# A change to a kernel

A Trainium2 kernel in raw Bass. Each change is traced through the code before it is run; then its result is given, and at the end why.

## The inputs

From the reference program:

~~~python
kernel_name = 'mk_xattn_ffn_d1_seqx_r8_5ba744'
~~~

The reference program's inputs, by name, type and shape:

~~~text
x: float32 [16, 256, 128]
ctx_768: float32 [16, 1601, 96]
L0_xattn_Wq: float32 [128, 1024]
L0_xattn_Wk: float32 [96, 1024]
L0_xattn_Wv: float32 [96, 1024]
L0_xattn_Wo: float32 [1024, 128]
L0_xattn_bo: float32 [128]
L0_ffn_router_weight: float32 [32, 128]
L0_ffn_router_bias: float32 [32]
L0_ffn_gate_w: float32 [32, 64, 128]
L0_ffn_up_w: float32 [32, 64, 128]
L0_ffn_down_w: float32 [32, 128, 64]
L0_ffn_shared_gate_w: float32 [128, 128]
L0_ffn_shared_up_w: float32 [128, 128]
L0_ffn_shared_down_w: float32 [128, 128]
~~~

## The kernel

This version passes the check below. Parts that the changes do not touch are left out, as marked.

~~~python
from contextlib import ExitStack
import concourse.bass as bass
from concourse import mybir
ALU = mybir.AluOpType
ACT = mybir.ActivationFunctionType
AX = mybir.AxisListType
F32 = mybir.dt.float32
F32R = mybir.dt.float32r
P = 128
BANK = 512
TOP_K, N_EGROUP, TOPK_EGROUP, ROUTE_SCALE = 4, 4, 2, 2.5
EPS = 1e-5
BIG = 1e30
def xattn_moe(nc, x, ctx_keys, ctx_turned, last_keys, attn_w, bo, router_wT, router_b, moe_w, w_rows, r_rows, out):
    T, D = x.shape[1], x.shape[2]
    B, DC, KEYS = ctx_turned.shape
    NC = KEYS - 1
    NQ = T * P // B
    DH, H = 64, 16
    E = router_wT.shape[1]
    NP = moe_w.shape[1]
    SCALE = float(DH) ** -0.5
    assert D == P and NQ == 2 * P and E == 32 and NP == E // 2 + 1
    GH = 4
    GQ = GH * NQ
    NGB = H // GH
    NG = B * NGB
    FULL = NC // P
    TAIL = NC - FULL * P
    S = FULL + 1
    MAXW = NC // 4
    NT = GQ // P
    NM = 4 * NT
    NCH = T // 4
    OW = DC + 1
    assert TAIL == P // 2 and NC % 4 == 0
    stack = ExitStack()
    with stack:
        def sb(where, name, shape, dt=F32):
            return where.enter_context(nc.sbuf_tensor(name, shape, dt))
        def sem(name):
            return stack.enter_context(nc.semaphore(name))
# ... lines 43 to 110 left out
            A_raw = sb(early, "A_raw", [P, NGB, 3, P])
        p_full = sb(att, "p_full", [P, 2, GQ])
        p_hi = sb(att, "p_hi", [P, 4, GQ], F32R)
# ... lines 114 to 130 left out
        st = stack.enter_context(nc.psum_tensor("st", [P, 2, 2, BANK], F32))
        op = stack.enter_context(nc.psum_tensor("op", [P, 2, BANK], F32))
        side = stack.enter_context(nc.psum_tensor("side", [P, 2, BANK], F32))
# ... lines 134 to 153 left out
        s_ab = sem("weight_products_made")
        s_abk = sem("weight_products_kept")
        s_Al = sem("A_lo_of_the_first_heads_kept")
        s_Ap = sem("A_lo_of_other_heads_kept")
        s_ch = sem("first_context_hi_kept")
        s_mx = sem("first_maxima_scores_made")
        s_mxd = sem("first_maxima_scores_used")
        s_fill = sem("side_job_made")
        s_drain = sem("side_job_used")
# ... lines 163 to 182 left out
        s_ex = sem("probabilities_made")
        s_lo = sem("probabilities_lo_kept")
        s_lo_pool = sem("probabilities_lo_kept_by_pool")
        s_pv = sem("output_accumulated")
        s_oe = sem("output_kept")
        s_rc = sem("denominators_inverted")
        s_wh = sem("moe_weights_hi_kept")
# ... lines 190 to 207 left out
        PLACES = {2: ("MM", "MM"), 3: ("MM", "M"), 4: ("MM", "MM"), 5: ("MM", "M"), 6: ("M", "MM"),
                  7: ("MM", "MM"), 8: ("MM", "MM"), 9: ("MM", "MM"), 10: ("MM", "M"), 11: ("", "T"),
                  12: ("", "", "ZQQ")}
        EXTRA = {1: {3: "V", 5: "U"}, 2: {5: "L", 3: "N"}, 3: {5: "R"}}
        KINDS = "MULNRZVTQ"
        JOBS0 = 6
        J0_X, J0_Q, J0_Q1, J0_T = 0, 1, 3, 5
        def places(g):
            i = g % NGB
            drop = {0: "Z", 1: "V", NG - 2: "LQ", NG - 1: "MTQ"}.get(g, "")
            at = {t: (ab[0], ab[1] + EXTRA.get(i, {}).get(t, ""), *ab[2:]) for t, ab in PLACES.items()}
            return {t: tuple("".join(o for o in part if o not in drop) for part in ab) for t, ab in at.items()}
        order = ["".join("".join(parts) for parts in places(g).values()) for g in range(NG)]
        first_job = [JOBS0 + sum(len(o) for o in order[:g]) for g in range(NG + 1)]
        JOBS_END = first_job[NG]
        def jobs_at(g):
            return {kind: [first_job[g] + j for j, o in enumerate(order[g]) if o == kind] for kind in KINDS}
        def turns(body):
            for b in range(B):
                for i in range(NGB):
                    body(b, i, b * NGB + i)
        def bank(j):
            return side[:, j % 2, :]
        HALF = 6
        def tile_of(s):
            return s if s < HALF else FULL if s == HALF else s - 1
        def step_of(tile):
            return tile if tile < HALF else tile + 1
        def rows(s):
            return TAIL if s == HALF else P
        DT = DC // 3
        def stacked(tile, n, banks):
            return [(tile[:, n, 0:2, 0:DC], banks[:, :, 0:DC]),
                    (tile[:, n, 2, 0:DC], banks[:, 0, DC:2 * DC]),
                    (tile[:, n, :, DC:P], banks[:, 1, DC:2 * DC].rearrange("p (k m) -> p k m", k=3))]
        def unstacked(tile, where, k):
            last = slice(3 * NQ, GQ)
            if k == 0:
                return [(tile[0:DC, 0:BANK], where[0:DC, :]),
                        (tile[0:DT, last], where[DC:P, 0:NQ]),
                        (tile[DT:2 * DT, last], where[DC:P, NQ:BANK])]
            return [(tile[0:DC, BANK:3 * NQ], where[0:DC, 0:NQ]),
                    (tile[2 * DT:DC, last], where[DC:P, 0:NQ])]
        POOL_STEPS = (3, 5, 7, 9, 12)
        DVE_STEPS = tuple(s for s in range(S) if s not in POOL_STEPS)
        def slot(s):
            return 3 if s == HALF else tile_of(s) % 3
        def wait_rest(eng, g, s):
            if s < 0:
                g, s = g - 1, s + S
            if g >= 0:
                mine, done = (POOL_STEPS, s_lo_pool) if s in POOL_STEPS else (DVE_STEPS, s_lo)
                eng.wait_ge(done, g * len(mine) + mine.index(s) + 1)
        PIECES = (slice(0, 3), slice(3, 6), slice(6, 9), slice(9, 13))
        def hslot(g):
            return g % 4
        block = stack.enter_context(nc.Block())
        @block.sync
        def _(sp):
# ... lines 267 to 278 left out
            def load_context(batch, pieces_split):
                sp.wait_ge(s_v, pieces_split)
                sp.dma_start(keys_tur[:, :], ctx_turned[batch]).then_inc(s_tur, 16)
                sp.dma_start(keys_nat[:, :, :], ctx_keys[batch]).then_inc(s_nat, 16)
            def send_max_row(used, slot):
                sp.wait_ge(s_drain, used)
                sp.dma_start(qT_hi[slot][DC:OW, :].bitcast(F32).rearrange("o (a b) -> o a b", b=P),
                             m_row[:, :].bitcast(F32)).then_inc(s_ml, 16)
            def send_denominators(g):
                sp.wait_ge(s_el, g + 1)
                sp.dma_start(den[:, 1, :], e_row[:, g % 2, :].rearrange("a (c d) -> a c d", d=16)).then_inc(s_dl, 16)
                sp.wait_ge(s_oe, g + 1)
                sp.dma_start(den[:, 0, :], oT[DC:OW, :].rearrange("o (a b) -> o a b", b=16)).then_inc(s_dl, 16)
            def spread_inverted(g):
                sp.wait_ge(s_rc, 2 * g + 2)
                sp.dma_start(r_rows[g % 2].rearrange("(a b) -> a b", b=16), inverse[:, :]).then_inc(s_rd, 16)
                sp.wait_ge(s_rd, 16 * (g + 1))
                sp.wait_ge(s_on, g)
                sp.dma_start(r_rep[:, :], r_rows[g % 2:g % 2 + 1, :].to_broadcast([DC, GQ])).then_inc(s_rr, 16)
            send_max_row(J0_T + 1, 0)
            load_context(1, NGB)
            def load_moe_weights(part, lo, hi):
                sp.dma_start(gud_raw[:, lo:hi, :, :], moe_w[:, lo:hi, :, :]).then_inc(s_mw[part], 16)
            def store_routing(batch):
                sp.wait_ge(s_rw, batch + 1)
                c, first = batch // 2, batch % 2 * 2 * P
                for run in range(4):
                    rows = w_rows[c, :, first:first + 2 * P].rearrange("e (t r j) -> e t r j", t=2, r=4)
                    sp.dma_start(rows[:, :, run, :],
                                 w_turned[run * E:(run + 1) * E, batch % 2, :].rearrange("e (t j) -> e t j", t=2)).then_inc(s_wd, 16)
            def spread_routing(c, part):
                if part == 0:
                    sp.wait_ge(s_wd, 128 * (c + 1))
                for half in range(2):
                    rows = w_rows[c, 8 * part + half:8 * part + 8:2, :].rearrange("(o e) t -> o e t", o=1)
                    sp.dma_start(w_rep[part][half * DH:(half + 1) * DH, :, :],
                                 rows.to_broadcast([DH, 4, BANK])).then_inc(s_wb[part], 16)
            def body(b, i, g):
                if g:
                    send_denominators(g - 1)
                    spread_inverted(g - 1)
                if i == NGB - 1 and b < B - 2:
                    load_context(b + 2, NGB * (b + 2))
                if g == NG - NGB:
                    sp.wait_ge(s_v, NG)
                    sp.wait_ge(s_oe, NG - 4)
                    load_moe_weights(0, 0, 4)
                    load_moe_weights(1, 4, 10)
                    load_moe_weights(2, 10, 16)
                if g == NG - 1:
                    sp.wait_ge(s_qk, (NG - 1) * S)
                    load_moe_weights(3, 16, NP)
                else:
                    send_max_row(jobs_at(g)["T"][0] + 1, (i + 1) % 2)
                    if i == NGB - 1 and b >= 2:
                        store_routing(b - 2)
            def store_output(c):
                sp.wait_ge(s_fin, c + 1)
                sp.dma_start(out[:, c * 4:c * 4 + 4, :], x1[:, c * 4 + 2:c * 4 + 6, :]).then_inc(s_out, 16)
# ... lines 338 to 344 left out
            for c in range(NCH - 1):
                for part in range(4):
                    sp.wait_ge(s_gm, c * (NP - 1) + 4 * (part + 1))
                    spread_routing(c + 1, part)
                    if part == 0 and c:
                        store_output(c - 1)
                if c == 2:
# ... lines 352 to 357 left out
        def _(pool):
            steps = [0]
            def link(ins):
                steps[0] += 1
                ins.then_inc(s_plink, 1)
                pool.wait_ge(s_plink, steps[0])
            def deviations(count, which):
                pool.wait_ge(s_var, count)
                pool.tensor_tensor(rstd[:, which], var_eps[:, which], power[:, which], ALU.pow).then_inc(s_rstd, 1)
# ... lines 367 to 391 left out
            def shift_turned(cols):
                return pool.tensor_scalar(keys_tur[:, cols], keys_tur[:, cols], keys_tur[:, NC:KEYS], None, ALU.subtract)
            def shift_values(tiles):
                n = tiles.stop - tiles.start
                return pool.tensor_tensor(keys_nat[:, tiles, :], keys_nat[:, tiles, :],
                                          keys_nat[:, S:S + 1, :].to_broadcast([P, n, DC]), ALU.subtract)
            def turned_lo(half, cols):
                full = slice(cols.start, min(cols.stop, FULL * P))
                pool.tensor_tensor(cT_lo[half][:, full], keys_tur[:, full],
                                   cT_hi[half][0:DC, full].bitcast(F32), ALU.subtract)
                if cols.stop == NC:
                    pool.tensor_tensor(cT_hi[half][0:DC, NC:NC + TAIL], keys_tur[:, FULL * P:NC],
                                       cT_hi[half][0:DC, FULL * P:NC].bitcast(F32), ALU.subtract)
            def values_lo(half, tiles):
                return pool.tensor_tensor(v_lo[half][:, tiles, 0:DC], keys_nat[:, tiles, :],
                                          v_hi[half][:, tiles, 0:DC].bitcast(F32), ALU.subtract)
# ... lines 408 to 411 left out
            shift_values(slice(0, S)).then_inc(s_ss, 1)
            pool.wait_ge(s_abk, 1)
            pool.tensor_tensor(A_lo[:, 1, :, :], A_raw[:, 1, :, :], A_hi[:, 1, :, :].bitcast(F32),
                               ALU.subtract).then_inc(s_Ap, 1)
            pool.wait_ge(s_ss, 1)
            pool.tensor_copy(v_hi[0][:, :, 0:DC], keys_nat[:, 0:S, :]).then_inc(s_sh, 1)
            pool.wait_ge(s_sh, 1)
            values_lo(0, slice(0, S)).then_inc(s_v, NGB)
            for c in (2, 3):
                pool.wait_ge(s_abk, c)
                pool.tensor_tensor(A_lo[:, c, :, :], A_raw[:, c, :, :], A_hi[:, c, :, :].bitcast(F32),
                                   ALU.subtract).then_inc(s_Ap, 1)
            def piece_shifted(b, i, g):
                if i == 0:
                    pool.wait_ge(s_nat, 16 * (b + 2))
                    pool.wait_ge(s_tur, 16 * (b + 2))
                shift_turned(slice(i * MAXW, (i + 1) * MAXW))
                shift_values(PIECES[i]).then_inc(s_ss, 1)
            def piece_hi(b, i, g):
                other, cols = (b + 1) % 2, slice(i * MAXW, (i + 1) * MAXW)
                pool.wait_ge(s_ss, g + 2)
                if i == 0 and g:
                    pool.wait_ge(s_oe, g)
                pool.tensor_copy(cT_hi[other][0:DC, cols], keys_tur[:, cols])
                pool.tensor_copy(v_hi[other][:, PIECES[i], 0:DC], keys_nat[:, PIECES[i], :]).then_inc(s_sh, 1)
            def piece_lo(b, i, g):
                pool.wait_ge(s_sh, g + 2)
                turned_lo((b + 1) % 2, slice(i * MAXW, (i + 1) * MAXW))
                values_lo((b + 1) % 2, PIECES[i]).then_inc(s_v, 1)
            def x2_rest(c):
                pool.wait_ge(s_xxh, c + 1)
                pool.tensor_tensor(x2_lo[:, c % 2, :], x2T[:, c * BANK:(c + 1) * BANK],
                                   x2_hi[:, c % 2, :].bitcast(F32), ALU.subtract).then_inc(s_xxl, 1)
            def body(b, i, g):
                for s in POOL_STEPS:
                    pool.wait_ge(s_ex, g * S + s + 1)
                    pool.tensor_tensor(p_lo[:, slot(s), :], p_full[:, (g * S + s) % 2, :],
                                       p_hi[:, slot(s), :].bitcast(F32), ALU.subtract).then_inc(s_lo_pool, 1)
                    if s == 12 and i == 1:
                        deviations(b + 2, slice(0, 4))
                    if s == 9 and g == 0:
                        pool.tensor_copy(B_hi[:, :, :, :], B_raw[:, :, :, :]).then_inc(s_Bh, 1)
                    if s == 9 and g == 1:
                        pool.wait_ge(s_bs, 1)
                        pool.wait_ge(s_Bh, 1)
                        pool.tensor_tensor(B_lo[:, :, :, :], B_raw[:, :, :, :], B_hi[:, :, :, :].bitcast(F32),
                                           ALU.subtract).then_inc(s_Bl, 1)
                    if b < B - 1 and s < 9:
                        {3: piece_shifted, 5: piece_hi, 7: piece_lo}[s](b, i, g)
                    elif g == NG - 1 and s == 7:
                        x2_rest(0)
            turns(body)
            for c in range(NCH):
                for q in range(NP):
                    g = c * NP + q
                    pool.wait_ge(s_hh, g + 1)
                    pool.tensor_tensor(h_lo[:, hslot(g), :], hid[:, hslot(g), :], h_hi[:, hslot(g), :].bitcast(F32),
                                       ALU.subtract).then_inc(s_hl, 1)
                    if c == 1 and q == 10:
                        deviations(B + 2, slice(2, 4))
                    if q == 9 and c + 1 < NCH:
                        x2_rest(c + 1)
        @block.tensor
        def _(pe):
            pe.wait_ge(s_id, 1)
            def turn_tokens(where, count, first):
                pe.wait_ge(s_xn, count)
                for t in range(2):
                    mm = pe.transpose(where[:, t * P:(t + 1) * P], xn[:, first + t, :], ident[:, :])
                mm.then_inc(s_fill, 1)
            def route_logits(where):
                for t in range(2):
                    mm = pe.matmul(where[:, t * E:(t + 1) * E], x2f[:, t * P:(t + 1) * P], rwT[:, :],
                                   start=True, stop=True)
                mm.then_inc(s_fill, 1)
            def multiply_weights(c, banks):
                k = c % 2
                for j in range(2):
                    r = slice(j * DH, (j + 1) * DH)
                    pe.matmul(banks[:, j, k * DC:(k + 1) * DC], aw[r, c, 0:P], aw[r, c, P:P + DC],
                              start=True, stop=True)
                for j in range(2):
                    r = slice(j * DH, (j + 1) * DH)
                    mm = pe.matmul(banks[0:DC, j, 2 * DC + k * P:2 * DC + (k + 1) * P],
                                   aw[r, c, P + DC:P + 2 * DC], aw[r, c, P + 2 * DC:448], start=True, stop=True)
                mm.then_inc(s_ab, 1)
            def project_queries(where, g, half, k):
                for block in ((0, 1), (2,))[k]:
                    o = where[:, block % 2 * NQ:(block % 2 + 1) * NQ]
                    pe.matmul(o, A_hi[:, g, block, :], x_hi[:, half, :], start=True, stop=False)
                    pe.matmul(o, A_hi[:, g, block, :], x_lo[:, half, :], start=False, stop=False)
                    mm = pe.matmul(o, A_lo[:, g, block, :], x_hi[:, half, :], start=False, stop=True)
                mm.then_inc(s_fill, 1)
            def max_scores(where, k, slot, par):
                tile, part = k % (NT), k // (NT)
                return pe.matmul(where[:, 0:MAXW], qT_hi[slot][0:DC, tile * P:(tile + 1) * P],
                                 cT_hi[par][0:DC, part * MAXW:(part + 1) * MAXW], start=True, stop=True)
            def turn_maxima(where):
                pe.transpose(where[0:NT, 0:P], m_neg[:, :], ident[:, :]).then_inc(s_fill, 1)
            def taken_off(where, batch):
                pe.matmul(where[:, 0:D], last_T[:, batch:batch + 1].to_broadcast([OW, P]), B_sum[:, :],
                          start=True, stop=True).then_inc(s_fill, 1)
            turn_tokens(bank(J0_X), 1, 0)
            pe.wait_ge(s_w[0], 16)
            multiply_weights(0, op)
            multiply_weights(1, op)
            pe.wait_ge(s_Al, 1)
            pe.wait_ge(s_drain, J0_X + 1)
            for k in range(2):
                project_queries(bank(J0_Q + k), 0, 0, k)
            pe.wait_ge(s_qh, 2)
            pe.wait_ge(s_ch, 1)
            for k in range(0, NM, 2):
                u = k // 2
                where = (st[:, 0], st[:, 1], op)[u % 3]
                if u >= 3:
                    pe.wait_ge(s_mxd, u - 2)
                elif u == 2:
                    pe.wait_ge(s_b0, 1)
                for j in range(2):
                    tile, part = u % (NT), u // (NT) * 2 + j
                    mm = pe.matmul(where[:, j, 0:MAXW], qT_hi[0][0:DC, tile * P:(tile + 1) * P],
                                   cT_hi[0][0:DC, part * MAXW:(part + 1) * MAXW], start=True, stop=True)
                mm.then_inc(s_mx, 1)
                if u == 3:
                    pe.wait_ge(s_drain, J0_Q + 2)
                    pe.wait_ge(s_w[1], 16)
                    multiply_weights(2, side)
                elif u == 5:
                    multiply_weights(3, side)
                elif u == 11:
                    pe.wait_ge(s_abk, 1)
                    pe.wait_ge(s_Ap, 1)
                    for k1 in range(2):
                        project_queries(bank(J0_Q1 + k1), 1, 0, k1)
            pe.wait_ge(s_w[2], 16)
            pe.wait_ge(s_mxd, NM // 2 - 2)
            multiply_weights(4, st[:, 1])
            multiply_weights(5, st[:, 1])
            pe.wait_ge(s_mxd, NM // 2 - 1)
            multiply_weights(6, op)
            multiply_weights(7, op)
            pe.wait_ge(s_mc, 1)
            pe.wait_ge(s_drain, J0_T - 1)
            turn_maxima(bank(J0_T))
            def scores(n, s, slot, par):
                tile = tile_of(s)
                keys = slice(tile * P, tile * P + P)
                halves = [slice(j * BANK, (j + 1) * BANK) for j in range(2)]
                into = st[:, (n + s) % 2]
                for j in range(2):
                    pe.matmul(into[:, j, :], cT_hi[par][:, keys], qT_hi[slot][:, halves[j]], start=True, stop=False)
                for j in range(2):
                    mm = pe.matmul(into[:, j, :], cT_hi[par][0:DC, keys], qT_lo[slot][:, halves[j]],
                                   start=False, stop=(s == HALF))
                for j in range(0 if s == HALF else 2):
                    mm = pe.matmul(into[:, j, :], cT_lo[par][:, keys], qT_hi[slot][0:DC, halves[j]],
                                   start=False, stop=True)
                mm.then_inc(s_qk, 1)
            def weigh(g, s, par):
                tile = tile_of(s)
                halves = [slice(j * BANK, (j + 1) * BANK) for j in range(2)]
                for j in range(2):
                    pe.matmul(op[0:OW, j, :], v_hi[par][:, tile, :], p_hi[:, slot(s), halves[j]],
                              start=(s == 0), stop=False)
                for j in range(2):
                    pe.matmul(op[0:OW, j, :], v_lo[par][:, tile, :], p_hi[:, slot(s), halves[j]],
                              start=False, stop=False)
                wait_rest(pe, g, s)
                for j in range(2):
                    mm = pe.matmul(op[0:OW, j, :], v_hi[par][:, tile, :], p_lo[:, slot(s), halves[j]],
                                   start=False, stop=(s == S - 1))
                mm.then_inc(s_pv, 1)
            def weigh_half(par):
                halves = [slice(j * BANK, (j + 1) * BANK) for j in range(2)]
                for j in range(2):
                    pe.matmul(op[0:OW, j, :], v_hi[par][:, FULL, :], p_hi[:, slot(HALF), halves[j]],
                              start=False, stop=False)
                for j in range(2):
                    mm = pe.matmul(op[0:OW, j, :], v_lo[par][:, FULL, :], p_hi[:, slot(HALF), halves[j]],
                                   start=False, stop=False)
                mm.then_inc(s_pv, 1)
            def project_outputs(where, g):
                pe.wait_ge(s_ol, g + 1)
                if g == 0:
                    pe.wait_ge(s_Bl, 1)
                i = g % NGB
                for k in range(3):
                    pe.matmul(where[:, 0:NQ], B_hi[:, i, k, :], o_hi[:, k, :], start=(k == 0), stop=False)
                    pe.matmul(where[:, 0:NQ], B_lo[:, i, k, :], o_hi[:, k, :], start=False, stop=False)
                    mm = pe.matmul(where[:, 0:NQ], B_hi[:, i, k, :], o_lo[:, k, :], start=False, stop=(k == 2))
                mm.then_inc(s_fill, 1)
            def turn_outputs(where):
                for t in range(2):
                    mm = pe.transpose(where[:, t * P:(t + 1) * P], y_sum[:, t * P:(t + 1) * P], ident[:, :])
                mm.then_inc(s_fill, 1)
            def body(b, i, g):
                n = g * S
                place = jobs_at(g)
                par, next_par = b % 2, (g + 1) // NGB % 2
                made = dict.fromkeys(KINDS, 0)
                def side_jobs(kinds):
                    for kind in kinds:
                        k = made[kind]
                        j = place[kind][k]
                        made[kind] += 1
                        where = bank(j)
                        pe.wait_ge(s_drain, j - 1)
                        if kind == "M":
                            if k == 0:
                                pe.wait_ge(s_qh, 2 * g + 4)
                            if i == NGB - 1 and k in (0, 3 * NT):
                                pe.wait_ge(s_sh, g + (1 if k == 0 else 2))
                            max_scores(where, k, (i + 1) % 2, next_par).then_inc(s_fill, 1)
                        elif kind == "L":
                            turn_tokens(where, b + 2, 0)
                        elif kind == "N":
                            turn_tokens(where, b + 2, 2)
                        elif kind == "R":
                            route_logits(where)
                        elif kind == "U":
                            if b == 0:
                                pe.wait_ge(s_bs, 1)
                                pe.wait_ge(s_bo, 32)
                            taken_off(where, b)
                        elif kind == "Z":
                            project_outputs(where, g - 1)
                        elif kind == "V":
                            pe.wait_ge(s_drain, jobs_at(g - 1)["Z"][0] + 1)
                            turn_outputs(where)
                        elif kind == "T":
                            pe.wait_ge(s_mc, g + 2)
                            turn_maxima(where)
                        else:
                            project_queries(where, (i + 2) % NGB, (g + 2) // NGB % 2, k)
                def qk(s):
                    if s - 2 == HALF:
                        pe.wait_ge(s_sum, g + 1)
                    else:
                        pe.wait_ge(s_ex, n + (s - 1))
                    scores(n, s, i % 2, par)
                def pv(s):
                    if s == 0 and g:
                        pe.wait_ge(s_oe, g)
                    if s == HALF:
                        wait_rest(pe, g, s)
                        weigh_half(par)
                    else:
                        pe.wait_ge(s_ex, n + s + 1)
                        weigh(g, s, par)
                at = places(g)
                for t in range(2, S):
                    qk(t)
                    side_jobs(at[t][0])
                    pv(t - 2)
                    side_jobs(at[t][1])
                pv(S - 2)
                side_jobs(at[S - 1][2])
                if g == NG - 1:
                    pv(S - 1)
                    return
                pe.wait_ge(s_ml, 16 * (g + 2))
                pe.wait_ge(s_ex, n + (S - 1))
                if i == NGB - 1:
                    pe.wait_ge(s_v, NGB * (b + 2))
                scores(n + S, 0, (i + 1) % 2, next_par)
                pe.wait_ge(s_ex, n + S)
                scores(n + S, 1, (i + 1) % 2, next_par)
                pv(S - 1)
            pe.wait_ge(s_v, NGB)
            pe.wait_ge(s_const, 2)
            pe.wait_ge(s_rl, 32)
            pe.wait_ge(s_ml, 16)
            scores(0, 0, 0, 0)
            pe.wait_ge(s_Ap, 3)
            scores(0, 1, 0, 0)
            turns(body)
            gate_ps, up_ps = st[:, 0], st[:, 1]
            def three(o, hi_w, lo_w, hi_x, lo_x, start=True, stop=True):
                pe.matmul(o, hi_w, hi_x, start=start, stop=False)
                pe.matmul(o, hi_w, lo_x, start=False, stop=False)
                return pe.matmul(o, lo_w, hi_x, start=False, stop=stop)
            def down(g):
                c, q = g // NP, g % NP
                if q == 0:
                    if c:
                        pe.wait_ge(s_yk, c)
                    else:
                        pe.wait_ge(s_oe, NG)
                pe.wait_ge(s_hl, g + 1)
                three(op[:, 0, :], gud_hi[:, q, 2, :], gud_lo[:, q, 2, :], h_hi[:, hslot(g), :], h_lo[:, hslot(g), :],
                      start=(q == 0), stop=(q == NP - 1)).then_inc(s_dn, 1)
            def turn_output(c):
                pe.wait_ge(s_yk, c + 1)
                for t in range(4):
                    mm = pe.transpose(op[:, 1, t * P:(t + 1) * P], yT[:, t * P:(t + 1) * P], ident[:, :])
                mm.then_inc(s_yt, 1)
            def last_batch_jobs(q):
                where = side[:, 0, :]
                if q == 6:
                    pe.wait_ge(s_drain, JOBS_END)
                    project_outputs(where, NG - 1)
                elif q == 8:
                    pe.wait_ge(s_drain, JOBS_END + 1)
                    turn_outputs(where)
                elif q == 12:
                    pe.wait_ge(s_drain, JOBS_END + 2)
                    turn_tokens(where, B + 2, 2)
                elif q == 15:
                    pe.wait_ge(s_drain, JOBS_END + 3)
                    route_logits(where)
            for c in range(NCH):
                for q in range(NP):
                    g = c * NP + q
                    if q == 0:
                        pe.wait_ge(s_xxl, c + 1)
                    if c == 0:
                        pe.wait_ge(s_wl, q + 1)
                    if g >= 2:
                        seen, pairs_seen = divmod(g - 2, NP)
                        if pairs_seen:
                            pe.wait_ge(s_gm, seen * (NP - 1) + pairs_seen)
                        else:
                            pe.wait_ge(s_si, g - 1)
                    hi, lo = x2_hi[:, c % 2, :], x2_lo[:, c % 2, :]
                    three(gate_ps[:, g % 2, :], gud_hi[:, q, 0, :], gud_lo[:, q, 0, :], hi, lo).then_inc(s_ga, 1)
                    if g >= 2:
                        pe.wait_ge(s_hd, g - 1)
                    three(up_ps[:, g % 2, :], gud_hi[:, q, 1, :], gud_lo[:, q, 1, :], hi, lo).then_inc(s_up, 1)
                    if g >= 3:
                        down(g - 3)
                    if c == 1:
                        last_batch_jobs(q)
                    if q == 4 and c:
                        turn_output(c - 1)
            for g in range(NCH * NP - 3, NCH * NP):
                down(g)
            turn_output(NCH - 1)
        @block.scalar
        def _(act):
            def tokens_hi(where, half, count):
                act.wait_ge(s_fill, count)
                act.activation(x_hi[:, half, :], where[:, 0:NQ], ACT.Copy).then_inc(s_xh, 1)
            def keep_x2(where, at):
                act.activation(x2T[:, at], where[:, 0:NQ], ACT.Copy).then_inc(s_x2, 1)
            def keep_exponentials(where, filled):
                act.wait_ge(s_fill, filled)
                act.activation(ex[:, :, :], where[:, 0:2 * E].rearrange("p (a b) -> p a b", b=E),
                               ACT.Exp, scale=-1.0).then_inc(s_ls, 1)
            def queries_hi(where, filled, k, slot):
                act.wait_ge(s_fill, filled)
                for into, made in unstacked(qT_hi[slot], where, k):
                    ins = act.activation(into, made, ACT.Copy)
                ins.then_inc(s_qh, 1)
            def keep_products(n, banks):
                if n:
                    act.wait_ge(s_ab, 2 * n + 2)
                    for tile in (A_raw, A_hi):
                        for into, made in stacked(tile, n, banks):
                            act.activation(into, made, ACT.Copy)
                act.activation(B_raw[0:DC, n, 0:2, :], banks[0:DC, :, 2 * DC:2 * DC + P], ACT.Copy)
                act.activation(B_raw[0:DC, n, 2, :], banks[0:DC, 0, 2 * DC + P:448], ACT.Copy)
                for k in range(3):
                    ins = act.activation(B_raw[DC:P, n, k, :], banks[k * DT:(k + 1) * DT, 1, 2 * DC + P:448], ACT.Copy)
                return ins
            act.preload_act_table(ACT.Exp)
            tokens_hi(bank(J0_X), 0, J0_X + 1)
            act.wait_ge(s_ab, 2)
            for into, made in stacked(A_hi, 0, op):
                ins = act.activation(into, made, ACT.Copy)
            ins.then_inc(s_xh, 1)
            act.wait_ge(s_tur, 16)
            act.activation(neg_last[:, :], keys_tur[:, NC:KEYS], ACT.Copy, scale=-1.0).then_inc(s_nl, 1)
            act.wait_ge(s_nl, 1)
            act.activation(cT_hi[0][0:DC, 0:NC], keys_tur[:, 0:NC], ACT.Identity,
                           bias=neg_last[:, :]).then_inc(s_ch, 1)
            for k in range(2):
                queries_hi(bank(J0_Q + k), J0_Q + k + 1, k, 0)
            act.wait_ge(s_Al, 1)
            keep_products(0, op).then_inc(s_b0, 1)
            keep_products(1, side).then_inc(s_abk, 1)
            for k in range(2):
                queries_hi(bank(J0_Q1 + k), J0_Q1 + k + 1, k, 1)
            keep_products(2, st[:, 1]).then_inc(s_abk, 1)
            keep_products(3, op).then_inc(s_abk, 1)
            def keep_last(group, kept):
                act.wait_ge(s_drain, kept)
                if group >= 2:
                    act.wait_ge(s_rc, 2 * (group - 1))
                act.activation(e_row[:, group % 2, :], m_row[:, :].bitcast(F32), ACT.Exp, scale=SCALE).then_inc(s_el, 1)
            def keep_output(steps):
                act.wait_ge(s_pv, steps)
                act.wait_ge(s_on, steps // S - 1)
                act.activation(oT[:, :], both(op[0:OW]), ACT.Copy).then_inc(s_oe, 1)
            def divided_hi(g, projected):
                act.wait_ge(s_on, g + 1)
                if g:
                    act.wait_ge(s_drain, projected)
                act.activation(o_hi[:, :, :], o_all[:, :, :], ACT.Copy).then_inc(s_oh, 1)
            keep_last(0, J0_T + 1)
            def weights_hi(q):
                act.wait_ge(s_mw[0 if q < 4 else 1 if q < 10 else 2 if q < 16 else 3], 16)
                act.activation(gud_hi[:, q, :, :], gud_raw[:, q, :, :], ACT.Copy).then_inc(s_wh, 1)
            def x2_hi_of(c):
                act.wait_ge(s_x2, B + (c == NCH - 1))
                act.activation(x2_hi[:, c % 2, :], x2T[:, c * BANK:(c + 1) * BANK],
                               ACT.Copy).then_inc(s_xxh, 1)
            def body(b, i, g):
                n = g * S
                place = jobs_at(g)
                def exp(s):
                    m, now = rows(s), (n + s) % 2
                    if s == HALF:
                        act.wait_ge(s_sum, g + 1)
                        made = s_half[:, :]
                    else:
                        act.wait_ge(s_qk, n + (s + 1))
                        made = both(st[:, now])
                    wait_rest(act, g, s - 2)
                    act.activation(p_full[0:m, now, :], made, ACT.Exp, scale=SCALE)
                    if s != HALF and tile_of(s) >= 3:
                        act.wait_ge(s_pv, n + step_of(tile_of(s) - 3) + 1)
                    act.activation(p_hi[0:m, slot(s), :], made, ACT.Exp,
                                   scale=SCALE).then_inc(s_ex, 1)
                def low_half():
                    act.wait_ge(s_qk, n + HALF + 1)
                    act.activation(s_half[:, :], both(st[TAIL:P, (n + HALF) % 2]), ACT.Copy).then_inc(s_low, 1)
                exp(0)
                if g:
                    keep_output(n)
                for s in range(1, S):
                    if s == HALF:
                        low_half()
                    if s == S - 2 and g:
                        divided_hi(g - 1, jobs_at(g - 1)["Z"][0] + 1 if g > 1 else 0)
                    exp(s)
                    if g == NG - 2 and 1 <= s <= 9:
                        weights_hi(s - 1)
                    elif g == NG - 1 and 2 <= s <= 9:
                        weights_hi(s + 7)
                    elif g == NG - 1 and s == 1:
                        x2_hi_of(0)
                    extra = EXTRA.get(i, {}).get(s)
                    if extra and place[extra]:
                        j = place[extra][0]
                        where, filled = bank(j), j + 1
                        if extra in "UV":
                            pass
                        elif extra == "L":
                            tokens_hi(where, (b + 1) % 2, filled)
                        elif extra == "N":
                            act.wait_ge(s_fill, filled)
                            keep_x2(where, slice(max(b - 1, 0) * NQ, max(b, 1) * NQ))
                        else:
                            keep_exponentials(where, filled)
                if g < NG - 1:
                    keep_last(g + 1, place["T"][0] + 1)
                for k, j in enumerate(place["Q"]):
                    queries_hi(bank(j), j + 1, k, i % 2)
            turns(body)
            keep_output(NG * S)
            act.preload_act_table(ACT.Silu)
            def hidden_hi(g):
                act.wait_ge(s_hd, g + 1)
                if g >= 4:
                    act.wait_ge(s_dn, g - 3)
                act.activation(h_hi[:, hslot(g), :], hid[:, hslot(g), :], ACT.Copy).then_inc(s_hh, 1)
            def keep_output_T(c):
                act.wait_ge(s_dn, c * NP + NP)
                act.activation(yT[:, :], op[:, 0, :], ACT.Copy).then_inc(s_yk, 1)
            for c in range(NCH):
                for q in range(NP):
                    g = c * NP + q
                    if q == 3 and c:
                        keep_output_T(c - 1)
                    if q == 8 and c + 1 < NCH:
                        x2_hi_of(c + 1)
                    act.wait_ge(s_ga, g + 1)
                    if q:
                        into = st[:, 0, g % 2, :]
                    else:
                        into = act_g[:, :]
                        if c:
                            act.wait_ge(s_hd, g - NP + 1)
                    act.activation(into, st[:, 0, g % 2, :], ACT.Silu).then_inc(s_si, 1)
                    if g:
                        hidden_hi(g - 1)
                    if c == 1 and q == 3:
                        divided_hi(NG - 1, jobs_at(NG - 1)["Z"][0] + 1)
                    elif c == 1 and q == 13:
                        act.wait_ge(s_fill, JOBS_END + 3)
                        keep_x2(side[:, 0, :], slice((B - 1) * NQ, B * NQ))
                    elif c == 1 and q == 16:
                        act.preload_act_table(ACT.Exp)
                        keep_exponentials(side[:, 0, :], JOBS_END + 4)
                        act.preload_act_table(ACT.Silu)
            hidden_hi(NCH * NP - 1)
            keep_output_T(NCH - 1)
        @block.vector
        def _(dve):
            steps = [0]
            def link(ins):
                steps[0] += 1
                ins.then_inc(s_link, 1)
                dve.wait_ge(s_link, steps[0])
            def carry():
                dve.memset(spare[:, :], 0.0)
            def first_stats(tiles, first):
                for q, tile in enumerate(tiles):
                    ins = dve.bn_stats(stats[:, first + q, :], x1[:, tile, :])
                link(ins)
            def last_stats(tiles, first):
                carry()
                for q in range(len(tiles)):
                    ins = dve.bn_aggr(moments[:, first + q, :], stats[:, first + q, :])
                link(ins)
                which = slice(first, first + len(tiles))
                dve.tensor_scalar(var_eps[:, which], moments[:, which, 1], EPS, None, ALU.add).then_inc(s_var, 1)
            def normalise(tiles, first, count):
                dve.wait_ge(s_rstd, count)
                for q, tile in enumerate(tiles, first):
                    ins = dve.tensor_scalar(xn[:, q, :], x1[:, tile, :], moments[:, q, 0:1], rstd[:, q:q + 1],
                                            ALU.subtract, ALU.mult)
                ins.then_inc(s_xn, 1)
            def tokens_lo(where, half, count):
                dve.wait_ge(s_xh, count)
                dve.tensor_tensor(x_lo[:, half, :], where[:, 0:NQ], x_hi[:, half, :].bitcast(F32),
                                  ALU.subtract).then_inc(s_drain, 1)
            def keep_x2f(where, count):
                dve.wait_ge(s_x2, count)
                dve.tensor_copy(x2f[:, :], where[:, 0:NQ]).then_inc(s_drain, 1)
            def queries_lo(where, count, k, slot):
                dve.wait_ge(s_qh, count)
                high = unstacked(qT_hi[slot], where, k)
                for (into, made), (kept, _) in zip(unstacked(qT_lo[slot], where, k), high):
                    ins = dve.tensor_tensor(into, made, kept.bitcast(F32), ALU.subtract)
                ins.then_inc(s_drain, 1)
            def combine_max():
                dve.tensor_reduce(m_neg[:, :], m_part[:, :, :], AX.X,
                                  ALU.max, negate=True).then_inc(s_mc, 1)
            def keep_max_rows(where, filled):
                dve.wait_ge(s_fill, filled)
                dve.tensor_copy(m_row[:, :], where[0:NT, 0:P]).then_inc(s_drain, 1)
            def invert_denominators(g):
                dve.wait_ge(s_dl, 32 * (g + 1))
                dve.tensor_reduce(inverse[:, :], den[:, :, :].rearrange("p t q -> p q t"), AX.X, ALU.add).then_inc(s_rc, 1)
                dve.wait_ge(s_rc, 2 * g + 1)
                dve.reciprocal(inverse[:, :], inverse[:, :]).then_inc(s_rc, 1)
            def divide_first(g):
                dve.wait_ge(s_rr, 16 * (g + 1))
                dve.tensor_tensor(o_all[0:DC, :, :].rearrange("p k t -> p (k t)"), oT[0:DC, 0:3 * NQ],
                                  r_rep[:, 0:3 * NQ], ALU.mult)
            def divide_last(g):
                for k in range(3):
                    third = slice(k * DT, (k + 1) * DT)
                    ins = dve.tensor_tensor(o_all[DC:P, k, :], oT[third, 3 * NQ:GQ], r_rep[third, 3 * NQ:GQ], ALU.mult)
                ins.then_inc(s_on, 1)
            def divided_lo(g):
                dve.wait_ge(s_oh, g + 1)
                dve.tensor_tensor(o_lo[:, :, :], o_all[:, :, :], o_hi[:, :, :].bitcast(F32),
                                  ALU.subtract).then_inc(s_ol, 1)
            def add_outputs(where, filled, g):
                dve.wait_ge(s_fill, filled)
                if g % NGB:
                    dve.tensor_tensor(y_sum[:, :], where[:, 0:NQ], y_sum[:, :], ALU.add).then_inc(s_drain, 1)
                else:
                    dve.tensor_copy(y_sum[:, :], where[:, 0:NQ]).then_inc(s_drain, 1)
            def add_batch(where, filled, tiles):
                dve.wait_ge(s_fill, filled)
                dve.tensor_tensor(x1[:, tiles, :], where[:, 0:NQ].rearrange("p (t d) -> p t d", t=2),
                                  x1[:, tiles, :], ALU.add).then_inc(s_drain, 1)
            def add_taken_off(where, filled, tiles):
                dve.wait_ge(s_fill, filled)
                plus = where[:, 0:D].rearrange("p (t d) -> p t d", t=1).to_broadcast([P, 2, D])
                dve.tensor_tensor(x1[:, tiles, :], plus, x1[:, tiles, :], ALU.add).then_inc(s_drain, 1)
            one = lambda t: t.rearrange("p t (g a) -> p t g a", a=1)
            square = [P, 2, N_EGROUP, N_EGROUP]
            def exponentials_seen(count):
                dve.wait_ge(s_ls, count)
                dve.memset(spare[:, :], 0.0).then_inc(s_drain, 1)
            def route_sigmoid():
                link(dve.tensor_scalar(ra[:, :, :], ex[:, :, :], 1.0, None, ALU.add))
                link(dve.reciprocal(sigmoid[:, :, :], ra[:, :, :]))
                bias = rb_rows[:, :].rearrange("p (a b) -> p a b", a=1).to_broadcast([P, 2, E])
                link(dve.tensor_tensor(choice[:, :, 0:E], sigmoid[:, :, :], bias, ALU.add))
            def route_scores():
                carry()
                for t in range(2):
                    for g in range(N_EGROUP):
                        ins = dve.max(top8[:, t * N_EGROUP + g, :],
                                      choice[:, t, g * (E // N_EGROUP):(g + 1) * (E // N_EGROUP)])
                link(ins)
                flat = g_sum[:, :, :].rearrange("p t g -> p (t g)")
                link(dve.tensor_tensor(flat, top8[:, :, 0], top8[:, :, 1], ALU.add))
# ... lines 1006 to 1022 left out
            def strike():
                carry()
                link(dve.memset(best8[:, :, TOP_K:8], -BIG))
                carry()
                for t in range(2):
                    ins = dve.match_replace(out=struck[:, t, :], in_to_replace=best8[:, t, :],
                                            in_values=choice[:, t, :], imm_value=BIG)
                link(ins)
# ... lines 1031 to 1053 left out
            for k in range(2):
                queries_lo(bank(J0_Q + k), k + 1, k, 0)
            for u in range(NM // 2):
                where = (st[:, 0], st[:, 1], op)[u % 3]
                tile, part = u % (NT), u // (NT) * 2
                if u == NM // 2 - 2:
                    for k in range(2):
                        queries_lo(bank(J0_Q1 + k), k + 3, k, 1)
                dve.wait_ge(s_mx, u + 1)
                dve.tensor_reduce(m_part[:, tile, part:part + 2], where[:, :, 0:MAXW], AX.X,
                                  ALU.max).then_inc(s_mxd, 1)
            dve.wait_ge(s_mxd, NM // 2)
            combine_max()
            keep_max_rows(bank(J0_T), J0_T + 1)
# ... lines 1068 to 1070 left out
            def weights_lo(q):
                dve.wait_ge(s_wh, q + 1)
                dve.tensor_tensor(gud_lo[:, q, :, :], gud_raw[:, q, :, :],
                                  gud_hi[:, q, :, :].bitcast(F32), ALU.subtract).then_inc(s_wl, 1)
            def body(b, i, g):
# ... lines 1076 to 1078 left out
                def lo(s):
                    if s in DVE_STEPS:
                        m = rows(s)
                        dve.wait_ge(s_ex, n + (s + 1))
                        into_lo = p_hi[TAIL:P, slot(s), :] if s == HALF else p_lo[:, slot(s), :]
                        dve.tensor_tensor(into_lo, p_full[0:m, (n + s) % 2, :],
                                          p_hi[0:m, slot(s), :].bitcast(F32), ALU.subtract).then_inc(s_lo, 1)
                def sum_half():
                    dve.wait_ge(s_low, g + 1)
                    dve.tensor_tensor(s_half[:, :], both(st[0:TAIL, (n + HALF) % 2]), s_half[:, :],
                                      ALU.add).then_inc(s_sum, 1)
                def side_jobs(kinds):
                    for kind in kinds:
# ... lines 1092 to 1095 left out
                        if kind == "M":
                            dve.wait_ge(s_fill, filled)
                            dve.tensor_reduce(m_part[:, k % NT, k // NT:k // NT + 1], where[:, 0:MAXW], AX.X, ALU.max).then_inc(s_drain, 1)
                            if k == NM - 1:
                                dve.wait_ge(s_drain, filled)
                                combine_max()
# ... lines 1102 to 1113 left out
                        elif kind == "T":
                            dve.wait_ge(s_ml, 16 * (g + 1))
                            dve.wait_ge(s_el, g + 1)
                            keep_max_rows(where, filled)
                        else:
                            queries_lo(where, 2 * g + 4 + k + 1, k, i % 2)
                def tokens_of(batch):
                    return [2 * batch + q for q in (4, 5, 0, 1)]
                def batch_stats():
                    if place["V"]:
                        dve.wait_ge(s_drain, place["V"][0] + 1)
                    first_stats(tiles[2:], 2)
                    last_stats(tiles, 0)
                def early_steps(group):
                    batch, place_in_batch = divmod(group, NGB)
                    those = tokens_of(batch)
                    if place_in_batch == 0:
                        first_stats(those[:2], 0)
                    elif place_in_batch == 1:
                        normalise(those, 0, batch + 2)
                    elif place_in_batch == 2:
                        strike()
                    else:
                        route_sigmoid()
                def late_steps(group):
                    if group % NGB == 1:
                        route_groups()
                    elif group % NGB == 2:
                        route_weights(group // NGB - 2)
                    elif group % NGB == 3:
                        route_scores()
# ... lines 1145 to 1149 left out
                for t in range(2, S):
# ... lines 1151 to 1157 left out
                    elif t == S - 2:
# ... lines 1159 to 1161 left out
                        side_jobs(at[t][0])
                    elif t == S - 3 and g:
                        side_jobs(at[t][0])
                        divide_first(g - 1)
                        divide_last(g - 1)
                    elif t > 2:
                        side_jobs(at[t][0])
                        lo(t - 1)
                    else:
                        side_jobs(at[t][0])
                    if t < S - 1:
                        side_jobs(at[t][1])
                    if t == 2:
                        lo(t - 1)
                    if g and t == 4:
                        invert_denominators(g - 1)
                    if g == NG - 1:
# ... lines 1179 to 1200 left out
            def add_output(c):
                dve.wait_ge(s_yt, c + 1)
                tiles = slice(c * 4 + 2, c * 4 + 6)
                dve.tensor_tensor(x1[:, tiles, :], op[:, 1, :].rearrange("p (a b) -> p a b", b=P),
                                  x1[:, tiles, :], ALU.add).then_inc(s_fin, 1)
            for c in range(NCH):
                for q in range(NP):
# ... lines 1208 to 1218 left out
                    if q:
                        dve.wait_ge(s_gm, c * (NP - 1) + q)
                    dve.tensor_tensor(hid[:, hslot(g), :], st[:, 1, g % 2, :], gu_mul[:, g % 2, :] if q else act_g[:, :],
                                      ALU.mult).then_inc(s_hd, 1)
                    if q == 6 and c:
                        add_output(c - 1)
                    where = side[:, 0, :]
# ... lines 1226 to 1263 left out
def kernel(**inputs):
# ... lines 1265 to 1294 left out
    args = [nc.dram_tensor("in_" + name, a.shape, F32, kind="ExternalInput").ap() for name, a in laid.items()]
    out = nc.dram_tensor("out_x", (P, 32, P), F32, kind="ExternalOutput").ap()
    w_rows = nc.dram_tensor("w_rows", (8, 32, 512), F32, kind="Internal").ap()
    r_rows = nc.dram_tensor("r_rows", (2, 1024), F32, kind="Internal").ap()
# ... lines 1299 to 1302 left out
~~~

## The check

Each version is built for the chip and then run in the instruction-level simulator with its race detector on. The run must end, and the outputs must be finite and agree with the reference within bounds. A version can fail by a data race, a semaphore race, a deadlock, NaN or inf, wrong values, a read of memory that it has not written, or a refusal by the build. The simulator fills memory that was never written with NaN and refuses most reads of bytes that still belong to an earlier tile. The race detector takes semaphore waits and drains, with what follows from them, as order. Queue order serves between TensorE's matmuls and transposes, except in the row-tile case below; on another engine it does not order a compute instruction's write after an earlier compute instruction's read, whatever the distance. It also counts as data races, when nothing orders them, two engines on one PSUM bank and 32-partition quadrant, reads included; two matmuls from different row tiles of one tiling mode into one bank and quadrant; and two Pool instructions in which different Q7 cores both read or both write the same 16 partitions, the cores being counted from each operand's start partition. A wait on an engine's compute instruction covers its earlier compute instructions. Most reads of SBUF or PSUM bytes last written under another tensor's name are refused, padding included.

## Change 1, to the kernel above

~~~diff
--- before.py
+++ after.py
@@ -548,12 +548,11 @@
             pe.wait_ge(s_mxd, NM // 2 - 2)
             multiply_weights(4, st[:, 1])
             multiply_weights(5, st[:, 1])
-            pe.wait_ge(s_mxd, NM // 2 - 1)
-            multiply_weights(6, op)
-            multiply_weights(7, op)
             pe.wait_ge(s_mc, 1)
             pe.wait_ge(s_drain, J0_T - 1)
             turn_maxima(bank(J0_T))
+            multiply_weights(6, op)
+            multiply_weights(7, op)
             def scores(n, s, slot, par):
                 tile = tile_of(s)
                 keys = slice(tile * P, tile * P + P)
@@ -643,6 +642,8 @@
                             pe.wait_ge(s_mc, g + 2)
                             turn_maxima(where)
                         else:
+                            if g == 0:
+                                pe.wait_ge(s_Ap, 3)
                             project_queries(where, (i + 2) % NGB, (g + 2) // NGB % 2, k)
                 def qk(s):
                     if s - 2 == HALF:
@@ -651,8 +652,11 @@
                         pe.wait_ge(s_ex, n + (s - 1))
                     scores(n, s, i % 2, par)
                 def pv(s):
-                    if s == 0 and g:
-                        pe.wait_ge(s_oe, g)
+                    if s == 0:
+                        if g:
+                            pe.wait_ge(s_oe, g)
+                        else:
+                            pe.wait_ge(s_abk, 3)
                     if s == HALF:
                         wait_rest(pe, g, s)
                         weigh_half(par)
@@ -683,7 +687,7 @@
             pe.wait_ge(s_rl, 32)
             pe.wait_ge(s_ml, 16)
             scores(0, 0, 0, 0)
-            pe.wait_ge(s_Ap, 3)
+            pe.wait_ge(s_abk, 2)
             scores(0, 1, 0, 0)
             turns(body)
             gate_ps, up_ps = st[:, 0], st[:, 1]
~~~

### Trace

1. Hunks, in order.
 - Hunk 1: PE setup. `pe.wait_ge(s_mxd, NM // 2 - 1)` goes; `multiply_weights(6, op)` and `(7, op)` move after `turn_maxima(bank(J0_T))`. Touches both banks of `op`, `s_ab`, `s_fill`.
 - Hunk 2: the "Q" side job gains `pe.wait_ge(s_Ap, 3)` for g == 0.
 - Hunk 3: `pv(0)` at g == 0 gains `pe.wait_ge(s_abk, 3)`; touches `op`.
 - Hunk 4: before `scores(0, 1, 0, 0)`, `s_Ap >= 3` becomes `s_abk >= 2`; touches `st[:, 1]`.

2. Sizes. NT = GQ // P = 1024 // 128 = 8, NM = 32, so the first-maxima loop has u = 0..15. `where` is (st0, st1, op)[u % 3]: u = 13 uses st1, u = 14 op, u = 15 st0. Old waits: `s_mxd >= 14` covers reductions u = 0..13 for st1; `s_mxd >= 15` covers u = 14 for op.

3. Does the moved write into `op` still follow the reduction u = 14? `pe.wait_ge(s_mc, 1)` comes first. DVE increments `s_mc` in `combine_max`, after `dve.wait_ge(s_mxd, NM // 2)`, meaning all 16 reductions are complete. So `s_mc >= 1` implies u = 14 and u = 15 are done. Products 0 and 1 in `op` were read by ACT's `stacked(A_hi, 0, op)` and `keep_products(0, op)`, the latter incrementing `s_b0`; PE waits `s_b0 >= 1` at u == 2. Other readers of op, such as the DVE's A_lo for c = 0 in omitted lines, precede `s_Al`, which PE also awaited. Closed by the `s_mc` wait.

4. Does ACT reach `keep_products(3, op)` without needing something behind it? ACT order: `keep_products(2, st[:, 1])` waits `s_ab >= 6`; `keep_products(3, op)` waits `s_ab >= 8`; then `keep_last(0, J0_T + 1)` waits `s_drain >= 6`. PE issues 4 and 5 (s_ab = 6), then waits `s_mc`, `s_drain >= 4`, transposes, then issues 6 and 7 (s_ab = 8). `s_mc` depends on DVE, whose reductions depend on `s_mx`. DVE's `queries_lo(bank(J0_Q1 + k), ...)` needs `s_qh` 3 and 4, which ACT gives before `keep_products(2)`. `s_drain >= 4` is within reach: J0_T - 1 = 4, the X and two Q drains plus the first Q1. No cycle.

5. Does `turn_maxima(bank(5))` into side[:, 1] still find its bank free? Jobs 3 and 4 use banks 1 and 0; job 5 uses bank 1, freed by `s_drain >= 4`. Unchanged.

6. `scores(0, 0)` writes st[:, 0]. Its last reader was u = 15, covered by `s_mc`. `scores(0, 1)` writes st[:, 1], holding products 4 and 5, read by ACT in `keep_products(2, ...)`. `s_abk` counts: 1 for n = 1, 2 for n = 2, 3 for n = 3. The increment is on the last activation and covers earlier ones on ACT. Does anyone else read st[:, 1]? Pool's `A_lo[:, c]` reads `A_raw` and `A_hi`, both SBUF. So `s_abk >= 2` covers every reader printed.

7. First `op` write after products 6 and 7 is `weigh(0, 0, par)` in `pv(0)`, at g == 0. The added `s_abk >= 3` precedes it, and also `s_ex >= 1`. ACT issues exp(0) after `keep_products(3, op)`, so the wait cannot be circular. For g > 0 the `s_oe` branch is kept.

8. Who relied on `s_Ap >= 3`? `A_lo[:, g]` is read in `project_queries`. Group 1 was awaited with `s_Ap >= 1` at u == 11. In body, "Q" at g reads (i + 2) % 4: g = 0 reads A index 2, g = 1 index 3, g = 2 index 0. Is there a "Q" at g = 0? PLACES[12] = ("", "", "ZQQ"), drop "Z" for g = 0, leaving "QQ"; so `s_Ap >= 3` runs there, before index 2 is read, and PE carries it to index 3. `A_hi` for 2 and 3 is written by ACT before `s_abk`, which Pool awaited for c = 2, 3. Closed.

9. Could the Pool now be late in a harmful way? Pool's c = 3 needs `s_abk >= 3`, then reaches body; its first step waits `s_ex >= 4`. PE's `pv(3)` waits on `s_lo_pool` through `wait_rest`, which comes after the A_lo work in Pool order, so progress holds. B_raw for n = 3 is read by Pool at s == 9, g == 0: Pool waited `s_abk >= 3` itself.

10. Did other PE reads lean on the `s_Ap` wait? Pool increments `s_Ap` second and third after `values_lo(0, ...)` gives `s_v`; `pe.wait_ge(s_v, NGB)` stands before `scores(0, 0)`, covering v_hi and v_lo. cT_lo[0] for `scores(0, 1)` was made in Pool's omitted lines 408 to 411, before `shift_values`, hence before `s_v`, or otherwise is guarded equally for `scores(0, 0)`. `project_outputs` for g = 0 awaits `s_Bl`; "M" writes only `side`, whose products 2 and 3 were drained at `s_abk >= 1`.

11. Semaphore thresholds: `s_abk` is incremented only by ACT in printed lines, `s_Ap` only by Pool, both monotone. Product pair 6 and 7 use the same row slices as before; tiles j = 0 and 1 go to separate banks of op, and k = 0 and 1 share a bank within one row tile each in the first loop, as before the move. The transpose now before them writes side[:, 1], not op.

12. Forecast: the riskiest new access is `weigh(0, 0)` starting on `op` while ACT copies products 6 and 7 out; `pe.wait_ge(s_abk, 3)` closes it. The waits removed are each replaced at the point of need, so the version is expected to pass.

Verdict before the run: it passes the check (chance of passing: 90 in 100).

### Result

The version failed with a data race.

~~~text
RaceCondition: Single-core race (core 0)
WRITE(p_hi) without proper synchronization with prior op READ(A_raw) which is Pool instruction #35, but this WRITE is only synchronized with Pool instructions through #34.
Prior Instruction I-1069 :  PL TensorTensor wait:S[weight_products_kept]>=2 out=[dt.float32r@A_lo_set+768:[[1536, 128], [1, 384]]] in=[dt.float32@A_raw_set+768:[[1536, 128], [1, 384]], dt.float32@A_hi_set+768:[[1536, 128], [1, 384]]] op=AluOpType.subtract  update:S[A_lo_of_other_heads_kept]++1
Current Instruction I-22758 : ACT Activation out=[dt.float32r@p_hi_set+2048:[[4096, 128], [1, 1024]]] in=[dt.float32@st_set:[[2048, 128], [1, 1024]], 0, 0.125, 0] func=ActivationFunctionType.Exp  update:S[probabilities_made]++1
~~~

## Trying a fix

The prior READ is Pool #35, the subtract for `c` = 2 (768 = 2 * 3 * P) from `A_raw`. The current WRITE is ACT's exponential into `p_hi` offset 2048, slot 2, hence `exp(2)` of group 0; it is ordered only after Pool #34. The two names likely share bytes, `A_raw` being in `early`. Formerly `s_Ap >= 3` preceded `scores(0, 1, 0, 0)`, so ACT inherited both remaining Pool reads through `s_qk >= 2`. Change 1 put `s_abk >= 2` there, which only ACT raises. The new Q wait comes at t = 12, too late. A repair must order reads 2 and 3 before every probability write from `exp(1)` on, `p_full` included. ACT itself can wait after `exp(0)`; `s_ex >= 2` then hands that order to other engines, and PE's earlier scores keep the change.

~~~diff
--- before.py
+++ after.py
@@ -844,4 +844,6 @@
                 if g:
                     keep_output(n)
+                else:
+                    act.wait_ge(s_Ap, 3)
                 for s in range(1, S):
                     if s == HALF:
~~~

Before `exp(1)` ACT now knows all three Pool subtractions are complete, covering `p_full`, `p_hi` and, through `s_ex`, the later `p_lo` writes. Pool needs `s_abk >= 3`, which ACT gives before `exp(0)`, and both earlier Pool waits are supplied by then, so no cycle appears. `exp(0)` had no such order in the passing kernel either. The remaining risk is a left-out write that leaned on PE's old wait between the first scores and `s_ex >= 2`. Chance of passing: 88 in 100.

The patched version passed the check.

The run confirms that ACT's wait closes the reported race without a deadlock; the patched version was not run on a chip. It is a cure, and PE's `scores(0, 1, 0, 0)` keeps its earlier place. As in the kernel before change 1, `exp(1)` cannot overlap Pool's last subtractions. "A repair must order reads 2 and 3 before every probability write" goes further than the message, which names only read 2 and slot 2. A wait before `exp(2)` is untested.

## Why change 1 failed

The rule is that a write to reused bytes needs an order after every earlier read of them, on whichever engine the read ran. `A_raw` comes from the scope `early`, and the smaller indentation of the `att` lines suggests that this scope had closed. Before the change, PE's `s_Ap` wait and ACT's `s_qk` waits together gave that order. The Trainium skill's architecture overview calls unsynchronised concurrent access to the same memory a real hazard, so a chip could read probabilities as weights into `A_lo`; how often is not run.

The trace in hindsight. Step 8 went wrong. It asked "Who relied on `s_Ap >= 3`?", looked only for readers of `A_lo` on PE, and ended "Closed." It assumed that a PE wait serves only PE's own reads.

The printed `A_raw = sb(early, ...)` followed by the dedented `p_hi = sb(att, ...)` showed possible reuse of bytes. Walking `exp(2)` then shows no wait on Pool past `s_v`: its `wait_rest` is for step 0 at g = 0, one of `DVE_STEPS`, so it waits on `s_lo` and not on Pool's `s_lo_pool`, and `s_qk` carries nothing newer. That the bytes do overlap is known only from the message.

Step 9 asked whether Pool could be late in a harmful way, but tested only progress and `B_raw`, not whether another engine's write could overtake Pool's late reads of `A_raw`. Step 10 again tested only "other PE reads". Step 12's claim that the removed waits "are each replaced at the point of need" is false for ACT's write; the patched version supplies that wait on ACT itself. Steps 3, 6 and 7 hold on recount for the banks of `op` and `st`, and step 4 for the absence of a cycle.

To carry over. When a wait is moved later on one engine, follow its old order through the semaphores to other engines, and check their accesses too, writes to tensors that may reuse the bytes of a closed scope among them, not only the waiting engine's reads.
